# A change to a kernel

A Trainium2 kernel in raw Bass for eight cores. Each change is traced through the code before it is run; then its result is given, and at the end why.

## The inputs

From the reference program:

~~~python
kernel_name = 'mk_sandwich_d1_jaxref_1024_f8de48'
def setup_inputs(seed: int = 0):
    np.random.seed(seed)
    _w = jnp.asarray
    def _L0_attn_setup():
        import math
        import jax, jax.numpy as jnp
        import numpy as np
        NUM_HEAD = 16
        BLOCK_SIZE = 2048
        def get_slopes(n):
            def pow2(n):
                start = 2 ** (-2 ** (-(math.log2(n) - 3)))
                return [start * start ** i for i in range(n)]
            if math.log2(n).is_integer():
                return pow2(n)
            c = 2 ** math.floor(math.log2(n))
            return pow2(c) + get_slopes(2 * c)[0::2][:n - c]
        key = jax.random.key(seed)
        ks = jax.random.split(key, 5)
        B, T, C = (4, 2048, 1024)
        x = jax.random.normal(ks[0], (B, T, C), dtype=jnp.float32)
        Wq = 0.02 * jax.random.normal(ks[1], (C, C), dtype=jnp.float32)
        Wk = 0.02 * jax.random.normal(ks[2], (C, C), dtype=jnp.float32)
        Wv = 0.02 * jax.random.normal(ks[3], (C, C), dtype=jnp.float32)
        Wo = 0.02 * jax.random.normal(ks[4], (C, C), dtype=jnp.float32)
        return {'x': x, 'Wq': Wq, 'Wk': Wk, 'Wv': Wv, 'Wo': Wo}
    _L0_attn_in = _L0_attn_setup()
    def _L0_ffn_setup():
        import jax, jax.numpy as jnp
        import numpy as np
        E = 8
        TOP_K = 2
        LN_EPS = 1e-05
        def _layernorm(x, g, b):
            mu = jnp.mean(x, axis=-1, keepdims=True)
            var = jnp.var(x, axis=-1, keepdims=True)
            return (x - mu) * jax.lax.rsqrt(var + LN_EPS) * g + b
        key = jax.random.key(seed)
        ks = jax.random.split(key, 4)
        B, T, H, HF = (4, 2048, 1024, 2048)
        s_in = 1.0 / np.sqrt(H)
        s_hid = 1.0 / np.sqrt(HF)
        return {'x': jax.random.normal(ks[0], (B, T, H), dtype=jnp.float32), 'ln_g': jnp.ones((H,), dtype=jnp.float32), 'ln_b': jnp.zeros((H,), dtype=jnp.float32), 'rW': jax.random.normal(ks[1], (H, E), dtype=jnp.float32) * s_in, 'rb': jnp.zeros((E,), dtype=jnp.float32), 'W1': jax.random.normal(ks[2], (E, H, HF), dtype=jnp.float32) * s_in, 'b1': jnp.zeros((E, HF), dtype=jnp.float32), 'W2': jax.random.normal(ks[3], (E, HF, H), dtype=jnp.float32) * s_hid, 'b2': jnp.zeros((E, H), dtype=jnp.float32)}
    _L0_ffn_in = _L0_ffn_setup()
    _d = {
        "L0_attn_x": _L0_attn_in["x"],
        "L0_attn_Wq": _L0_attn_in["Wq"],
        "L0_attn_Wk": _L0_attn_in["Wk"],
        "L0_attn_Wv": _L0_attn_in["Wv"],
        "L0_attn_Wo": _L0_attn_in["Wo"],
        "L0_ffn_ln_g": _L0_ffn_in["ln_g"],
        "L0_ffn_ln_b": _L0_ffn_in["ln_b"],
        "L0_ffn_rW": _L0_ffn_in["rW"],
        "L0_ffn_rb": _L0_ffn_in["rb"],
        "L0_ffn_W1": _L0_ffn_in["W1"],
        "L0_ffn_b1": _L0_ffn_in["b1"],
        "L0_ffn_W2": _L0_ffn_in["W2"],
        "L0_ffn_b2": _L0_ffn_in["b2"],
    }
    _x0 = _d["L0_attn_x"]
    _d["L0_attn_x"] = jax.random.normal(jax.random.fold_in(jax.random.key(seed), 1), (8, 2048, 1024), dtype=_x0.dtype)
    del _x0
    return _d
~~~

## The kernel

This version passes the check below. Parts that the changes do not touch are left out, as marked.

~~~python
import math
import contextlib
import numpy as np
import concourse.bass as bass
import concourse.mybir as mybir
from concourse.bass_utils import run_bass_kernel_spmd
F32 = mybir.dt.float32
BF16 = mybir.dt.bfloat16
I32 = mybir.dt.int32
AF = mybir.ActivationFunctionType
ALU = mybir.AluOpType
AX = mybir.AxisListType.X
C = 1024
NH = 16
E = 8
HF = 2048
EPS = 1e-5
T = 2048
NC4 = 4
NPL = 23
BSZ = 256
TABR = 7 * 2048 + NPL * BSZ
SPARE = 256
KB = 1024
GRP = []
# ... lines 26 to 30 left out
NST = _f
NIT = NST + 2
NG = len(GRP)
STEP = [(g, kb) for g in range(NG) for kb in range(GRP[g][3])]
SUBW = [128, 256] + [512] * 6
PLN = 3
def _slopes(n):
    start = 2 ** (-(2 ** (-(math.log2(n) - 3))))
    return [start * start ** i for i in range(n)]
def _mask_counts():
    cnt, n = {}, 0
    for s, (g, kb) in enumerate(STEP):
        if kb >= 4 * GRP[g][0]:
            n += 1
            cnt[s] = n
    return cnt
class Plan:
# ... lines 48 to 94 left out
    def add(self, k):
        self.num[k] = len(self.unit)
        self.unit.append(k)
    def whole(self, it, k):
        self.add(k)
        npart = 4 if k[0] in "QKVO" else 1
        for i in range(npart):
            self.at[it].append((self.num[k], i, npart))
        self.end[it].append(self.num[k])
    def special(self, it, due):
        for d in sorted(due):
            if d[0] <= it:
                due.remove(d)
                kind, o = d[1]
                self.whole(it, d[1])
                if kind == "Z":
                    due.append([it + 3, ("R", o)])
                if kind == "R":
                    self.pos["e2"].setdefault(it + 2, []).append(o)
                    due.append([it + 3, ("P", o)])
                return
    def spread(self, c, p):
        o0 = 4 * (c - 1)
        t0 = 4 * (c + 1)
        if c == 0:
            return {0: [("V", t, 1) for t in range(4)] + [("X", 4)], 1: [("X", 5), ("V", 4, 0)],
                    2: [("X", 6), ("V", 4, 1)], 3: [("X", 7), ("V", 5, 0)], 4: [("V", 5, 1), ("V", 6, 0)],
                    5: [("V", 6, 1)], 6: [("V", 7, 0)], 7: [("V", 7, 1)]}[p]
        if c < 3:
            return {0: [("X", t0)],
                    1: [("X", t0 + 1), ("O", o0, 0), ("O", o0, 1)],
                    2: [("X", t0 + 2), ("V", t0, 0), ("V", t0, 1)],
# ... lines 127 to 131 left out
        if p in (1, 2, 4, 5):
            i = {1: 0, 2: 1, 4: 2, 5: 3}[p]
            return [("O", o0 + i, 0), ("O", o0 + i, 1)]
        return []
def build_core_program():
    nc = bass.Bass("TRN2", target_bir_lowering=False)
    def din(name, shape, dt):
        return nc.dram_tensor(name, shape, dt, kind="ExternalInput").ap()
    def dscr(name, shape, dt):
        return nc.dram_tensor(name, shape, dt, kind="Internal").ap()
# ... lines 142 to 145 left out
    wo_in = din("wo", [128, 8, 1024], F32)
    w1_in = din("w1", [E * 4 * 128, 4096], F32)
    w2_in = din("w2", [E * 4 * 128, 4096], F32)
    b1_in = din("b1h", [E * 128, 16], F32)
    b2_in = din("b2h", [E, C], F32)
# ... lines 151 to 156 left out
    y_out = nc.dram_tensor("y", [T, C], F32, kind="ExternalOutput").ap()
# ... lines 158 to 163 left out
    U = pl.unit
    N = pl.num
    MK = _mask_counts()
    slope = _slopes(NH)
    BLK = [p // 2 + (12 if p % 2 else 0) for p in range(NPL)]
    es = contextlib.ExitStack()
    with es:
        arena = es.enter_context(nc.sbuf_tensor("arena", [128, 208 * KB - 256], mybir.dt.uint8))
        base = nc.lookup_mloc(arena).addr
        def vt(name, shape, dt, off):
            return nc.alloc_sbuf_tensor_at(name, shape, dt, offset=base + off)
        WQ = vt("WQ", [128, 8192], BF16, 0)
        WK = vt("WK", [128, 8192], BF16, 16 * KB)
        WV = vt("WV", [128, 8192], BF16, 32 * KB)
        z1T = [vt("z1Ta", [128, 4096], BF16, 48 * KB), vt("z1Tb", [128, 4096], BF16, 56 * KB)]
        kT = vt("kT", [128, 16384], BF16, 64 * KB)
        VS = vt("VS", [128, 16384], BF16, 96 * KB)
        FS = vt("FS", [128, 1024], BF16, 128 * KB)
        WO = vt("WO", [128, 8192], BF16, 132 * KB)
# ... lines 183 to 187 left out
        zTr = vt("zTr", [128, 1024], BF16, 178 * KB)
        xr = vt("xr", [128, 1024], F32, 180 * KB)
        z1s = vt("z1s", [128, 1024], BF16, 184 * KB)
        at_ = [vt("at0", [128, 1024], F32, 186 * KB), vt("at1", [128, 1024], F32, 190 * KB)]
        xt_ = [vt("xt0", [128, 1024], F32, 194 * KB), vt("xt1", [128, 1024], F32, 198 * KB)]
        zt = vt("zt", [128, 1024], BF16, 202 * KB)
        CB = 204 * KB
        cst = vt("cstS", [128, 96], F32, CB)
        bfc = vt("bfcS", [128, 384], BF16, CB + 384)
        rwg = vt("rwg", [128, 64], BF16, CB + 1152)
        rwb = vt("rwb", [128, 64], BF16, CB + 1280)
        rbc = vt("rbc", [128, 8], F32, CB + 1408)
        rwf = vt("rwf", [128, 64], F32, CB + 1440)
        st1 = vt("st1", [128, 32], F32, CB + 1696)
        stO = vt("stO", [128, 64], F32, CB + 1824)
        rsc = vt("rsc", [128, 128], F32, CB + 2080)
        mrun = vt("mrun", [128, 8], BF16, CB + 2592)
        mcur = vt("mcur", [128, 32], BF16, CB + 2624)
        epsv = vt("epsv", [128, 2], F32, CB + 2688)
        posi = vt("posi", [128, 4], I32, CB + 2720)
        dat = vt("dat", [128, 8], F32, CB + 2752)
        xh = [vt("xh%d" % i, [128, 1024], F32, (148 + 4 * i) * KB) for i in range(4)]
        z1h = [vt("z1h%d" % i, [128, 1024], BF16, (132 + 2 * i) * KB) for i in range(5)]
        ta = [vt("ta%d" % i, [128, 1024], F32, (64 + 4 * i) * KB) for i in range(4)]
        tx = [vt("tx%d" % i, [128, 1024], F32, (80 + 4 * i) * KB) for i in range(4)]
        tz = [vt("tz%d" % i, [128, 1024], BF16, (96 + 2 * i) * KB) for i in range(4)]
        tzT = [vt("tzT%d" % i, [128, 1024], BF16, (104 + 2 * i) * KB) for i in range(4)]
        tst = vt("tst", [128, 128], F32, 112 * KB)
        trs = vt("trs", [128, 512], F32, 113 * KB)
        tpos = vt("tpos", [128, 8], I32, 115 * KB)
        tdat = vt("tdat", [128, 16], F32, 115 * KB + 64)
        xsc = vt("xsc", [128, 1024], F32, 116 * KB)
        W1s = [vt("W1a", [128, 16384], BF16, 0), vt("W1b", [128, 16384], BF16, 64 * KB)]
        W2s = [vt("W2a", [128, 16384], BF16, 32 * KB), vt("W2b", [128, 16384], BF16, 96 * KB)]
        yb = [vt("yb%d" % i, [128, 2048], F32, (132 + 8 * i) * KB) for i in range(2)]
        hT = vt("hT", [128, 4096], BF16, 148 * KB)
        b2s = [vt("b2a", [128, 1024], F32, 156 * KB), vt("b2b", [128, 1024], F32, 160 * KB)]
        zg = [vt("zg%d" % i, [128, 2048], BF16, (164 + 4 * i) * KB) for i in range(3)]
        zT = [vt("zTa", [128, 2048], BF16, 176 * KB), vt("zTb", [128, 2048], BF16, 180 * KB)]
        b1s = [vt("b1s%d" % i, [128, 16], F32, 186 * KB + 64 * i) for i in range(3)]
        lst = [vt("lst%d" % i, [128, 4], F32, 187 * KB + 32 * i) for i in range(6)]
        toki = [vt("toki%d" % i, [128, 2], I32, 188 * KB + 32 * i) for i in range(6)]
        idx = vt("idx", [128, 7 * NPL], I32, 189 * KB)
        fst = vt("fst", [128, 16 * 20], F32, 190 * KB)
        x1f = vt("x1f", [128, 16384], F32, 64 * KB)
        accf = vt("accf", [128, 16384], F32, 0)
# ... lines 234 to 244 left out
        PB = [es.enter_context(nc.psum_tensor("pb%d" % i, [128, 512], F32)) for i in range(8)]
        def pbf(i):
            return PB[i][:, :].bitcast(BF16)
        def ap(t, off, dims):
            a = t if isinstance(t, bass.AP) else t[:, :]
            return bass.AP(tensor=a.tensor, offset=a.offset + off, ap=[a.ap[0]] + dims)
        def sem(name):
            return es.enter_context(nc.semaphore(name))
        s_c, s_c2, s_small = sem("s_c"), sem("s_c2"), sem("s_small")
        s_init = sem("s_init")
        s_xh = [sem("s_xh%d" % i) for i in range(4)]
        s_x, s_st, s_rq, s_z1 = sem("s_x"), sem("s_st"), sem("s_rq"), sem("s_z1")
        s_wq, s_wk = [sem("s_wq%d" % i) for i in range(8)], [sem("s_wk%d" % i) for i in range(8)]
        s_wv, s_wo = [sem("s_wv0"), sem("s_wv1")], sem("s_wo")
        s_fu = sem("s_fu")
        s_f = [sem("s_f0"), sem("s_f1")]
        s_sc, s_ex, s_mk, s_pv = sem("s_sc"), sem("s_ex"), sem("s_mk"), sem("s_pv")
        s_dn, s_nm, s_rc, s_at = sem("s_dn"), sem("s_nm"), sem("s_rc"), sem("s_at")
        s_sa, s_r1, s_x1, s_sx, s_r2, s_u, s_z = (sem("s_sa"), sem("s_r1"), sem("s_x1"), sem("s_sx"), sem("s_r2"),
                                                  sem("s_u"), sem("s_z"))
        s_x0, s_x1s, s_us, s_zs = sem("s_x0"), sem("s_x1s"), sem("s_us"), sem("s_zs")
        s_m, s_d, s_e2, s_ps = sem("s_m"), sem("s_d"), sem("s_e2"), sem("s_ps")
        s_tab, s_ttab = [sem("s_tab0"), sem("s_tab1")], sem("s_ttab")
        s_dd = sem("s_dd")
        s_tx0 = [sem("s_tx0%d" % i) for i in range(4)]
        s_to, s_tsa, s_ta, s_tx, s_tsx, s_tr2, s_tu, s_tz_ = (sem("s_to"), sem("s_tsa"), sem("s_ta"), sem("s_tx"),
                                                             sem("s_tsx"), sem("s_tr2"), sem("s_tu"), sem("s_tz"))
        s_tzt, s_tze, s_trt, s_tlg, s_tm, s_td, s_te2, s_tp, s_tps = (
            sem("s_tzt"), sem("s_tze"), sem("s_trt"), sem("s_tlg"), sem("s_tm"), sem("s_td"), sem("s_te2"),
            sem("s_tp"), sem("s_tps"))
        s_idx = sem("s_idx")
        s_wf = [[sem("s_wf%d_%d" % (h, q)) for q in range(8)] for h in range(2)]
        s_ls = [sem("s_ls%d" % i) for i in range(6)]
        s_li = sem("s_li")
        s_zg = [sem("s_zg%d" % i) for i in range(3)]
        s_b1 = [sem("s_b1%d" % i) for i in range(3)]
        s_b2 = [sem("s_b20"), sem("s_b21")]
        s_t, s_te, s_h, s_ge, s_m2, s_ye, s_y, s_ad = (sem("s_t"), sem("s_te"), sem("s_h"), sem("s_ge"), sem("s_m2"),
                                                       sem("s_ye"), sem("s_y"), sem("s_ad"))
        s_x1l = [sem("s_x1l%d" % i) for i in range(4)]
        s_al = [sem("s_al%d" % i) for i in range(8)]
        s_fs, s_fr, s_fo, s_yo = sem("s_fs"), sem("s_fr"), sem("s_fo"), sem("s_yo")
        def evacuated(e, n):
            e.wait_ge(s_f[n % 2], n // 2 + 1)
        def off0(s):
            g, kb = STEP[s]
            return max(0, kb - 4 * GRP[g][0]) * 128
        block = es.enter_context(nc.Block())
        @block.sync
        def _(e):
            e.dma_start(out=xh[0][:, :], in_=x_in[0:128, :]).then_inc(s_xh[0], 16)
            e.dma_start(out=bfc[:, :], in_=bfc_in).then_inc(s_c, 16)
            e.dma_start(out=xh[1][:, :], in_=x_in[128:256, :]).then_inc(s_xh[1], 16)
            e.dma_start(out=FS[:, :], in_=f_in).then_inc(s_c2, 16)
            for t in range(2, 4):
                e.dma_start(out=xh[t][:, :], in_=x_in[t * 128:(t + 1) * 128, :]).then_inc(s_xh[t], 16)
            e.dma_start(out=cst[:, :], in_=cst_in).then_inc(s_c, 16)
            e.dma_start(out=rwf[:, :], in_=rw_in).then_inc(s_c2, 16)
            e.dma_start(out=xr[:, :], in_=x_in[512:640, :]).then_inc(s_x, 16)
            e.wait_ge(s_fu, N[("Q", 0, 1)] + 1)
            e.dma_start(out=tab, in_=tab0_in).then_inc(s_dd, 16)
            e.dma_start(out=zd[T:T + SPARE, :], in_=z0_in).then_inc(s_dd, 16)
            e.dma_start(out=accd[T:T + SPARE, :], in_=x_in[0:SPARE, :]).then_inc(s_dd, 16)
            for it in range(NIT + 6):
                for t in pl.pos["lns"].get(it + 4, []) if it else \
                        [t for k in range(5) for t in pl.pos["lns"].get(k, [])]:
                    e.wait_ge(s_z1, t)
                    e.dma_start(out=xr[:, :], in_=x_in[t * 128:(t + 1) * 128, :]).then_inc(s_x, 16)
                for o in pl.pos["sa"].get(it, []):
                    if o >= 2:
                        e.wait_ge(s_x1s, 16 * (o - 1))
                        e.wait_ge(s_u, o - 1)
                    e.dma_start(out=xt_[o % 2][:, :], in_=x_in[o * 128:(o + 1) * 128, :]).then_inc(s_x0, 16)
                for o in pl.pos["x1"].get(it - 1, []):
                    e.wait_ge(s_x1, o + 1)
                    e.dma_start(out=x1d[o * 128:(o + 1) * 128, :], in_=xt_[o % 2][:, :]).then_inc(s_x1s, 16)
                    e.wait_ge(s_x1s, 16 * (o + 1))
                for o in pl.pos["z"].get(it - 1, []):
                    e.wait_ge(s_u, o + 1)
                    e.dma_start(out=accd[o * 128:(o + 1) * 128, :], in_=at_[o % 2][:, :]).then_inc(s_us, 16)
                    e.wait_ge(s_z, o + 1)
                    e.dma_start(out=zd[o * 128:(o + 1) * 128, :], in_=zt[:, :]).then_inc(s_zs, 16)
                    e.wait_ge(s_us, 16 * (o + 1))
                    e.wait_ge(s_zs, 16 * (o + 1))
            e.wait_ge(s_sc, 2 * NST)
            for i in range(4):
                e.dma_start(out=tx[i][:, :], in_=x_in[(12 + i) * 128:(13 + i) * 128, :]).then_inc(s_tx0[i], 16)
            for i in range(4):
                o = 12 + i
                e.wait_ge(s_tx, i + 1)
                e.dma_start(out=x1d[o * 128:(o + 1) * 128, :], in_=tx[i][:, :]).then_inc(s_x1s, 16)
                e.wait_ge(s_tz_, i + 1)
                e.dma_start(out=zd[o * 128:(o + 1) * 128, :], in_=tz[i][:, :]).then_inc(s_zs, 16)
                e.wait_ge(s_tu, i + 1)
                e.dma_start(out=accd[o * 128:(o + 1) * 128, :], in_=ta[i][:, :]).then_inc(s_us, 16)
            e.wait_ge(s_x1s, 16 * 16)
            e.wait_ge(s_m2, 16 * 22)
            for k in range(4):
                e.dma_start(out=x1f[:, k * 4096:(k + 1) * 4096].rearrange("p (t c) -> p t c", t=4),
                            in_=x1d[k * 512:(k + 1) * 512, :].rearrange("(t p) c -> p t c", p=128)
                            ).then_inc(s_x1l[k], 16)
            e.wait_ge(s_m2, 16 * 23)
            e.wait_ge(s_ad, 32 * NPL)
            for k in range(8):
                e.dma_start(out=accf[:, k * 2048:(k + 1) * 2048].rearrange("p (t c) -> p t c", t=2),
                            in_=accd[k * 256:(k + 1) * 256, :].rearrange("(t p) c -> p t c", p=128)
                            ).then_inc(s_al[k], 16)
            for t in range(16):
                e.wait_ge(s_fo, t + 1)
                e.dma_start(out=y_out[t * 128:(t + 1) * 128, :], in_=accf[:, t * 1024:(t + 1) * 1024]
                            ).then_inc(s_yo, 16)
            e.wait_ge(s_yo, 16 * 16)
        @block.gpsimd
        def _(e):
            def wqk(dc):
                e.dma_start(out=WQ[:, dc * 1024:(dc + 1) * 1024], in_=wq_in[:, dc, :]).then_inc(s_wq[dc], 16)
                e.dma_start(out=WK[:, dc * 1024:(dc + 1) * 1024], in_=wk_in[:, dc, :]).then_inc(s_wk[dc], 16)
            last_w = e.to_reg(E * 512 - 1)
            last_b2 = e.to_reg(E - 1)
            wqk(0)
            for half in range(2):
                e.dma_start(out=WV[:, :].rearrange("p (cc d) -> p cc d", cc=8)[:, :, half * 512:(half + 1) * 512],
                            in_=wv_in[:, :, half * 512:(half + 1) * 512]).then_inc(s_wv[half], 16)
                if half == 0:
                    e.wait_ge(s_xh[3], 16)
                    wqk(1)
            for dc in range(2, 8):
                wqk(dc)
            for it in range(NIT + 6):
                if it == 10:
                    e.wait_ge(s_fu, N[("X", 4)] + 1)
                    e.dma_start(out=WO[:, :], in_=wo_in.rearrange("p cc d -> p (cc d)")).then_inc(s_wo, 16)
                for n in pl.end[it - 1] if 1 <= it <= NIT else []:
                    if U[n][0] == "P":
                        o = U[n][1]
                        if o == 0:
                            e.wait_ge(s_dd, 48)
                        e.wait_ge(s_ps, o + 1)
                        for k in range(2):
                            e.indirect_dma_start(
                                out=tab, out_offset=bass.IndirectOffsetOnAxis(
                                    posi[:, (o % 2) * 2 + k:(o % 2) * 2 + k + 1], 0),
                                in_=dat[:, (o % 2) * 4 + 2 * k:(o % 2) * 4 + 2 * k + 2], in_offset=None
                            ).then_inc(s_tab[o % 2], 16)
            e.wait_ge(s_fu, N[("K", 3, 7)] + 1)
            for q in range(4):
                e.dma_start(out=W1s[0][:, q * 4096:(q + 1) * 4096], in_=w1_in[q * 128:(q + 1) * 128, :]
                            ).then_inc(s_wf[0][q], 16)
            for q in range(4):
                e.dma_start(out=W2s[0][:, q * 4096:(q + 1) * 4096], in_=w2_in[q * 128:(q + 1) * 128, :]
                            ).then_inc(s_wf[0][4 + q], 16)
            e.wait_ge(s_tps, 1)
            for i in range(4):
                for k in range(2):
                    e.indirect_dma_start(
                        out=tab, out_offset=bass.IndirectOffsetOnAxis(tpos[:, k * 4 + i:k * 4 + i + 1], 0),
                        in_=tdat[:, (i * 2 + k) * 2:(i * 2 + k) * 2 + 2], in_offset=None).then_inc(s_ttab, 16)
            def list_gather(p):
                e.indirect_dma_start(out=lst[p % 6][:, :], out_offset=None, in_=tab4,
                                     in_offset=bass.IndirectOffsetOnAxis(idx[:, p:p + 1], 0)).then_inc(s_ls[p % 6], 16)
            def z_gather(p):
                e.wait_ge(s_li, p + 1)
                if p >= 3:
                    e.wait_ge(s_t, 2 * (p - 2))
                for i in range(2):
                    e.indirect_dma_start(out=zg[p % 3][:, i * 1024:(i + 1) * 1024], out_offset=None, in_=zd,
                                         in_offset=bass.IndirectOffsetOnAxis(toki[p % 6][:, i:i + 1], 0)).then_inc(s_zg[p % 3], 16)
            def b1_gather(p):
                if p >= 3:
                    e.wait_ge(s_ge, 16 * (p - 2))
                e.indirect_dma_start(out=b1s[p % 3][:, :], out_offset=None, in_=b1_in,
                                     in_offset=bass.IndirectOffsetOnAxis(idx[:, 6 * NPL + p:6 * NPL + p + 1], 0)).then_inc(s_b1[p % 3], 16)
            def b2_gather(p):
                if p >= 2:
                    e.wait_ge(s_y, p - 1)
                e.indirect_dma_start(out=b2s[p % 2][:, :], out_offset=None, in_=b2_in,
                                     in_offset=bass.IndirectOffsetOnAxis(idx[:, 5 * NPL + p:5 * NPL + p + 1], 0),
                                     bounds_check=last_b2, oob_is_err=False).then_inc(s_b2[p % 2], 16)
            def w_gather(p, q):
                h = p % 2
                if p >= 2:
                    if q < 4:
                        e.wait_ge(s_h, 16 * (p - 2) + 4 * (q + 1))
                    else:
                        e.wait_ge(s_m2, 16 * (p - 2) + 4 * (q - 3))
                src = w1_in if q < 4 else w2_in
                col = (1 + q % 4) * NPL + p
                dst = W1s[h] if q < 4 else W2s[h]
                e.indirect_dma_start(out=dst[:, (q % 4) * 4096:(q % 4 + 1) * 4096], out_offset=None, in_=src,
                                     in_offset=bass.IndirectOffsetOnAxis(idx[:, col:col + 1], 0),
                                     bounds_check=last_w, oob_is_err=False).then_inc(s_wf[h][q], 16)
            def y_scatter(p):
                e.wait_ge(s_y, p + 1)
                if p >= 1:
                    e.wait_ge(s_ad, 32 * p)
                for i in range(2):
                    e.indirect_dma_start(out=accd, out_offset=bass.IndirectOffsetOnAxis(toki[p % 6][:, i:i + 1], 0),
                                         in_=yb[p % 2][:, i * 1024:(i + 1) * 1024], in_offset=None,
                                         compute_op=ALU.add).then_inc(s_ad, 16)
# ... lines 444 to 453 left out
            z_gather(1)
            e.wait_ge(s_us, 16 * 16)
            e.wait_ge(s_x1s, 16 * 16)
            for q in range(8):
                w_gather(1, q)
# ... lines 459 to 477 left out
        def _(e):
            def unit_part(n, i, npart):
# ... lines 480 to 485 left out
                if kind == "X":
                    t = k[1]
                    e.wait_ge(s_z1, t + 1)
                    src = z1h[t] if t < 5 else z1s
                    for cc in range(8):
                        r = e.transpose(pbf(bk)[:, cc * 128:(cc + 1) * 128], src[:, cc * 128:(cc + 1) * 128], ident)
                elif kind in "QK":
                    c, dc = k[1], k[2]
                    W = WQ if kind == "Q" else WK
# ... lines 495 to 498 left out
                    for cc in range(lo, hi):
                        r = e.matmul(PB[bk][:, :], W[:, dc * 1024 + cc * 128:dc * 1024 + cc * 128 + 128],
                                     z1T[c % 2][:, cc * 512:(cc + 1) * 512], start=(cc == 0), stop=(cc == 7))
                elif kind == "V":
                    t, half = k[1], k[2]
                    c, j = t // 4, t % 4
# ... lines 505 to 507 left out
                    for cc in range(lo, hi):
                        r = e.matmul(PB[bk][:, :], z1T[c % 2][:, cc * 512 + j * 128:cc * 512 + j * 128 + 128],
                                     WV[:, cc * 1024 + half * 512:cc * 1024 + half * 512 + 512],
                                     start=(cc == 0), stop=(cc == 7))
                elif kind == "O":
                    o, half = k[1], k[2]
                    c, j = o // 4, o % 4
# ... lines 515 to 521 left out
                elif kind == "Z":
                    o = k[1]
                    e.wait_ge(s_z, o + 1)
                    for cc in range(8):
                        r = e.transpose(pbf(bk)[:, cc * 128:(cc + 1) * 128], zt[:, cc * 128:(cc + 1) * 128], ident)
# ... lines 527 to 541 left out
                if i == npart - 1:
                    r.then_inc(s_fu, 1)
            def scores(s):
                g, kb = STEP[s]
# ... lines 546 to 550 left out
                for hp in range(2):
# ... lines 552 to 554 left out
                    e.matmul(PB[2 * (s % 2) + hp][:, q0:512],
                             kT[r0:r0 + 64, p * 2048 + kb * 128:p * 2048 + kb * 128 + 128],
                             qT[g % 2][r0:r0 + 64, q0:512], start=True, stop=True,
                             tile_position=(r0, 0)).then_inc(s_sc, 1)
            def weighted(s):
                g, kb = STEP[s]
                c, p, f, kn = GRP[g]
                q0 = off0(s)
                if kb == 0 and g >= 1:
                    e.wait_ge(s_dn, g)
                    e.wait_ge(s_nm, g)
                if g == 0:
                    evacuated(e, N[("V", kb, 0)])
                if kb == 0 and c == 0 and p == 4:
                    for t in range(4):
                        evacuated(e, N[("V", t, 1)])
                if kb == 0 and c >= 1 and p == 0:
                    for t in range(4 * c, 4 * c + 4):
                        evacuated(e, N[("V", t, 0)])
# ... lines 574 to 592 left out
            for it in range(NIT):
                if it < NST:
                    scores(it)
                for (n, i, npart) in pl.at[it]:
# ... lines 597 to 601 left out
            def out_part(i, lo, hi):
                for cc in range(lo, hi):
                    for half in range(2):
                        r = e.matmul(PB[tbk[i][half]][:, :], aT[1][:, cc * 512 + i * 128:cc * 512 + i * 128 + 128],
                                     WO[:, cc * 1024 + half * 512:cc * 1024 + half * 512 + 512],
                                     start=(cc == 0), stop=(cc == 7))
                return r
            e.wait_ge(s_ex, 2 * NST)
            e.wait_ge(s_at, 31)
            out_part(0, 0, 7)
# ... lines 612 to 646 left out
                r = e.matmul(PB[3][:, i * 8:i * 8 + 8], cmask, mcur[:, i * 8:i * 8 + 8], start=False, stop=True)
            r.then_inc(s_tp, 1)
            def turn(p):
                e.wait_ge(s_zg[p % 3], 32 * (p // 3 + 1))
                for k in range(2):
                    if p >= 1:
                        e.wait_ge(s_te, 2 * (p - 1) + k + 1)
                    for j in range(4):
                        for i in range(2):
                            cc = 4 * k + j
                            r = e.transpose(pbf(6 + k)[:, j * 256 + i * 128:j * 256 + i * 128 + 128],
                                            zg[p % 3][:, i * 1024 + cc * 128:i * 1024 + cc * 128 + 128], ident)
                    r.then_inc(s_t, 1)
            e.wait_ge(s_tps, 1)
            turn(0)
            for p in range(NPL):
                h = p % 2
                e.wait_ge(s_te, 2 * (p + 1))
                for fc in range(16):
                    if fc % 4 == 0:
                        e.wait_ge(s_wf[h][fc // 4], 16 * (p // 2 + 1))
                    if 16 * p + fc >= 2:
                        e.wait_ge(s_ge, 16 * p + fc - 1)
                    for cc in range(8):
                        w0 = (fc // 4) * 4096 + cc * 512 + (fc % 4) * 128
                        r = e.matmul(PB[4 + fc % 2][:, 0:256], W1s[h][:, w0:w0 + 128],
                                     zT[h][:, cc * 256:(cc + 1) * 256], start=(cc == 0), stop=(cc == 7))
                    r.then_inc(s_h, 1)
                if p + 1 < NPL:
                    turn(p + 1)
                if p >= 1:
                    e.wait_ge(s_ye, 4 * p)
                for fc in range(16):
                    e.wait_ge(s_ge, 16 * p + fc + 1)
                    if fc % 4 == 0:
                        e.wait_ge(s_wf[h][4 + fc // 4], 16 * (p // 2 + 1))
                    for i in range(2):
                        for hs in range(2):
                            r = e.matmul(PB[2 * i + hs][:, :], hT[:, fc * 256 + i * 128:fc * 256 + i * 128 + 128],
                                         W2s[h][:, fc * 1024 + hs * 512:fc * 1024 + hs * 512 + 512],
                                         start=(fc == 0), stop=(fc == 15))
                    r.then_inc(s_m2, 1)
        @block.scalar
        def _(e):
            def rs(st, v, o):
                e.activation(st[:, o:o + 1], st[:, v:v + 1], AF.Ln, bias=epsv[:, 0:1], scale=1.0)
                e.drain()
                return e.activation(st[:, o + 1:o + 2], st[:, o:o + 1], AF.Exp, bias=0.0, scale=-0.5)
            def rs2(st, v, o):
                e.activation(st[:, o:o + 1], st[:, v:v + 1], AF.Ln, bias=epsv[:, 0:1], scale=1.0)
                e.drain()
                e.activation(st[:, o + 1:o + 2], st[:, o:o + 1], AF.Exp, bias=0.0, scale=-0.5)
                e.activation(st[:, o + 2:o + 3], st[:, o:o + 1], AF.Exp, bias=0.0, scale=-1.0)
                e.drain()
                e.activation(st[:, o + 3:o + 4], st[:, o + 2:o + 3], AF.Ln, bias=epsv[:, 1:2], scale=-EPS)
                e.drain()
                return e.activation(st[:, o + 4:o + 5], st[:, o + 3:o + 4], AF.Exp, bias=0.0, scale=-0.5)
            def ln_r(t):
                sp = st1[:, (t % 2) * 16:(t % 2) * 16 + 16]
                e.wait_ge(s_st, t + 1)
                rs(sp, 13, 14).then_inc(s_rq, 1)
# ... lines 708 to 710 left out
            for it in range(NIT + 20):
                if it < NST:
                    g, kb = STEP[it]
                    c, p, f, kn = GRP[g]
                    q0 = off0(it)
                    w = SUBW[p]
                    for hp in range(2):
                        h = 2 * p + hp
                        e.wait_ge(s_sc, 2 * it + hp + 1)
                        if it >= 4:
                            e.wait_ge(s_pv, it - 3)
# ... lines 722 to 727 left out
                for g in range(NG):
                    c, p, f, kn = GRP[g]
                    if f + kn + 1 == it:
                        e.wait_ge(s_pv, f + kn)
# ... lines 732 to 738 left out
                for n in pl.end[it] if it < NIT else []:
                    if U[n][0] == "O":
                        o, half = U[n][1], U[n][2]
                        e.wait_ge(s_fu, n + 1)
                        if o >= 2 and half == 0:
                            e.wait_ge(s_us, 16 * (o - 1))
                            e.wait_ge(s_z, o - 1)
                        e.copy(at_[o % 2][:, half * 512:(half + 1) * 512], PB[6 + n % 2][:, :]
                               ).then_inc(s_f[n % 2], 1)
                for t in pl.pos["lnr"].get(it, []):
# ... lines 749 to 759 left out
            def norm_in(i):
                st = tst[:, i * 32:i * 32 + 32]
                e.wait_ge(s_tsa, i + 1)
                rs(st, 13, 14)
                e.activation(st[:, 24:25], st[:, 12:13], AF.Copy, bias=0.0, scale=-1.0)
                e.drain()
                e.activation(st[:, 25:26], st[:, 24:25], AF.Copy, bias=0.0, scale=st[:, 15:16])
                e.drain()
                for half in range(2):
                    r = e.activation(ta[i][:, half * 512:(half + 1) * 512], PB[tbk[i][half]][:, :], AF.Identity,
                                     bias=st[:, 25:26], scale=st[:, 15:16])
                r.then_inc(s_ta, 1)
            def second(i):
                st = tst[:, i * 32:i * 32 + 32]
                e.wait_ge(s_tsx, i + 1)
                rs2(st, 17, 18).then_inc(s_tr2, 1)
            def evac_z(i):
                e.wait_ge(s_tzt, i + 1)
                e.copy(tzT[i][:, :], pbf(tbk[i][0])).then_inc(s_tze, 1)
            for j in range(7):
                if 0 <= j - 2 < 4:
                    evac_z(j - 2) if j - 2 < 0 else None
                if j < 4:
                    norm_in(j)
                if 0 <= j - 1 < 4:
                    second(j - 1)
                if 0 <= j - 2 < 4:
                    evac_z(j - 2)
            e.wait_ge(s_td, 1)
            e.activation(trs[:, 244:248], trs[:, 240:244], AF.Exp, bias=0.0, scale=1.0).then_inc(s_te2, 1)
            for p in range(NPL):
                e.wait_ge(s_b1[p % 3], 16 * (p // 3 + 1))
                if p >= 1:
                    e.wait_ge(s_m2, 16 * p)
                for fc in range(16):
                    e.wait_ge(s_h, 16 * p + fc + 1)
                    e.activation(hT[:, fc * 256:(fc + 1) * 256], PB[4 + fc % 2][:, 0:256], AF.Gelu,
                                 bias=b1s[p % 3][:, fc:fc + 1], scale=1.0).then_inc(s_ge, 1)
            for t in range(16):
                st = fst[:, t * 20:t * 20 + 20]
                e.wait_ge(s_fs, t + 1)
                rs(st, 13, 14)
                e.activation(st[:, 16:17], st[:, 12:13], AF.Copy, bias=0.0, scale=-1.0)
                e.drain()
                e.activation(st[:, 17:18], st[:, 16:17], AF.Copy, bias=0.0, scale=st[:, 15:16])
                e.drain()
                e.activation(accf[:, t * 1024:(t + 1) * 1024], accf[:, t * 1024:(t + 1) * 1024], AF.Identity,
                             bias=st[:, 17:18], scale=st[:, 15:16]).then_inc(s_fr, 1)
        @block.vector
        def _(e):
            def stats(st, so, do, b0, b1):
                e.bn_stats(st[:, so:so + 6], b0)
                e.bn_stats(st[:, so + 6:so + 12], b1)
                e.drain()
                return e.bn_aggr(st[:, do:do + 2], st[:, so:so + 12])
            def halves(b):
                return b[:, 0:512], b[:, 512:1024]
            def ln_s(t):
                sp = st1[:, (t % 2) * 16:(t % 2) * 16 + 16]
                xb = xh[t] if t < 4 else xr
                if t < 4:
                    e.wait_ge(s_xh[t], 16)
                else:
                    e.wait_ge(s_x, 16 * (t - 3))
                if t >= 2:
                    e.wait_ge(s_z1, t - 1)
                stats(sp, 0, 12, *halves(xb)).then_inc(s_st, 1)
            def ln_z(t):
                sp = st1[:, (t % 2) * 16:(t % 2) * 16 + 16]
                xb = xh[t] if t < 4 else xr
                zb = z1h[t] if t < 5 else z1s
                e.wait_ge(s_rq, t + 1)
                if t >= 6:
                    e.wait_ge(s_fu, N[("X", t - 1)] + 1)
                e.tensor_scalar(zb[:, :], xb[:, :], sp[:, 12:13], sp[:, 15:16], ALU.subtract, ALU.mult
                                ).then_inc(s_z1, 1)
            def top2(q, nt, logits, bc_rb, rel):
                def b3(off):
                    return ap(q, off, [[8, nt], [1, 8]])
                def col(off):
                    return ap(q, off, [[1, nt]])
                def spread(off):
                    return ap(q, off, [[1, nt], [0, 8]])
                rv = ap(rev, 0, [[0, nt], [1, 8]])
                s = 48 * nt
# ... lines 845 to 868 left out
            def picks(q, nt, tok, dt_):
                s = 48 * nt
                e.tensor_scalar(ap(q, s + 14 * nt, [[1, nt]]), ap(q, s + 13 * nt, [[1, nt]]), 1.0, None, ALU.add)
                e.drain()
                e.reciprocal(ap(q, s + 15 * nt, [[1, nt]]), ap(q, s + 14 * nt, [[1, nt]]))
                e.drain()
                e.tensor_copy(ap(dt_, 1, [[4, nt]]), ap(q, s + 15 * nt, [[1, nt]]))
                e.tensor_tensor(ap(dt_, 3, [[4, nt]]), ap(q, s + 15 * nt, [[1, nt]]), ap(q, s + 13 * nt, [[1, nt]]),
                                ALU.mult)
                e.tensor_copy(ap(dt_, 0, [[4, nt], [2, 2]]), ap(tok, 0, [[1, nt], [0, 2]]))
            def rows(q, nt, ranks, rel, pos):
                s = 48 * nt
                for k in range(2):
                    r = e.tensor_tensor(ap(q, (32 + 8 * k) * nt, [[8, nt], [1, 8]]), ranks,
                                        ap(q, (16 + 8 * k) * nt, [[8, nt], [1, 8]]), ALU.mult)
                if rel is not None:
                    r.then_inc(rel, 1)
                e.drain()
                e.reduce_sum(ap(q, s + 6 * nt, [[1, 2 * nt]]), ap(q, 32 * nt, [[8, 2 * nt], [1, 8]]), axis=AX)
                e.drain()
                return e.tensor_tensor(pos, ap(q, s + 6 * nt, [[1, 2 * nt]]), ap(q, s + 8 * nt, [[1, 2 * nt]]), ALU.add)
            def evac(n):
                k = U[n]
                kind = k[0]
                bk = 6 + n % 2
                e.wait_ge(s_fu, n + 1)
                if kind == "X":
                    t = k[1]
                    c, j = t // 4, t % 4
                    e.tensor_copy(ap(z1T[c % 2], j * 128, [[512, 8], [1, 128]]),
                                  pbf(bk).rearrange("p (cc t) -> p cc t", cc=8)).then_inc(s_f[n % 2], 1)
                elif kind == "Q":
                    c, dc = k[1], k[2]
                    e.tensor_copy(qT[(8 * c + dc) % 2][:, :], PB[bk][:, :]).then_inc(s_f[n % 2], 1)
                elif kind == "K":
                    c, dc = k[1], k[2]
                    e.tensor_copy(kT[:, dc * 2048 + c * 512:dc * 2048 + c * 512 + 512], PB[bk][:, :]
                                  ).then_inc(s_f[n % 2], 1)
                elif kind == "V":
                    t, half = k[1], k[2]
                    if n < pl.nhead:
                        e.wait_ge(s_c2, 32)
                    e.tensor_tensor(VS[:, t * 1024 + half * 512:t * 1024 + half * 512 + 512],
                                    PB[bk][:, :], FS[:, half * 512:half * 512 + 512], ALU.mult
                                    ).then_inc(s_f[n % 2], 1)
                elif kind == "C":
                    e.tensor_tensor(rbc[:, :], PB[bk][:, 0:8], rbrow, ALU.add).then_inc(s_f[n % 2], 1)
                elif kind == "Z":
# ... lines 917 to 955 left out
            for it in range(NIT + 20):
# ... lines 957 to 974 left out
                for o in pl.pos["sa"].get(it, []):
                    evacuated(e, N[("O", o, 0)])
                    evacuated(e, N[("O", o, 1)])
                    if o >= 2:
                        e.wait_ge(s_r2, o - 1)
                    stats(stO[:, (o % 2) * 32:(o % 2) * 32 + 32], 0, 12, *halves(at_[o % 2])).then_inc(s_sa, 1)
                for o in pl.pos["x1"].get(it, []):
                    st = stO[:, (o % 2) * 32:(o % 2) * 32 + 32]
# ... lines 983 to 986 left out
                    e.drain()
                    e.tensor_tensor(xt_[o % 2][:, :], at_[o % 2][:, :], xt_[o % 2][:, :], ALU.add).then_inc(s_x1, 1)
                    e.drain()
                for o in pl.pos["sx"].get(it, []):
                    stats(stO[:, (o % 2) * 32:(o % 2) * 32 + 32], 0, 16, *halves(xt_[o % 2])).then_inc(s_sx, 1)
                for o in pl.pos["u"].get(it, []):
                    st = stO[:, (o % 2) * 32:(o % 2) * 32 + 32]
                    e.wait_ge(s_r2, o + 1)
                    e.tensor_scalar(at_[o % 2][:, :], xt_[o % 2][:, :], st[:, 16:17], st[:, 19:20],
                                    ALU.subtract, ALU.mult).then_inc(s_u, 1)
                    e.drain()
                for o in pl.pos["z"].get(it, []):
                    st = stO[:, (o % 2) * 32:(o % 2) * 32 + 32]
                    if o >= 1:
                        e.wait_ge(s_fu, N[("Z", o - 1)] + 1)
                        e.wait_ge(s_zs, 16 * o)
                    e.tensor_scalar(zt[:, :], at_[o % 2][:, :], st[:, 22:23], None, ALU.mult).then_inc(s_z, 1)
                for g in range(NG):
                    c, p, f, kn = GRP[g]
                    if f + kn + 2 == it:
                        if p == 0 and c >= 2:
                            e.wait_ge(s_fu, N[("O", 4 * (c - 2) + 3, 1)] + 1)
                        if p < PLN:
                            e.wait_ge(s_dn, g + 1)
# ... lines 1011 to 1018 left out
            def t_stats(i):
                e.wait_ge(s_to, i + 1)
                stats(tst[:, i * 32:i * 32 + 32], 0, 12, PB[tbk[i][0]][:, :], PB[tbk[i][1]][:, :]).then_inc(s_tsa, 1)
            def t_x1(i):
                st = tst[:, i * 32:i * 32 + 32]
                e.wait_ge(s_ta, i + 1)
                e.wait_ge(s_tx0[i], 16)
                e.tensor_tensor(tx[i][:, :], ta[i][:, :], tx[i][:, :], ALU.add).then_inc(s_tx, 1)
                e.drain()
                stats(st, 0, 16, *halves(tx[i])).then_inc(s_tsx, 1)
            def t_z(i):
                st = tst[:, i * 32:i * 32 + 32]
                e.wait_ge(s_tr2, i + 1)
                e.tensor_scalar(ta[i][:, :], tx[i][:, :], st[:, 16:17], st[:, 19:20], ALU.subtract, ALU.mult
                                ).then_inc(s_tu, 1)
                e.drain()
                e.tensor_scalar(tz[i][:, :], ta[i][:, :], st[:, 22:23], None, ALU.mult).then_inc(s_tz_, 1)
# ... lines 1036 to 1100 left out
            def tokens(p):
                e.wait_ge(s_ls[p % 6], 16 * (p // 6 + 1))
                if p >= 6:
                    e.wait_ge(s_ad, 32 * (p - 5))
                e.tensor_copy(toki[p % 6][:, :], ap(lst[p % 6], 0, [[2, 2]])).then_inc(s_li, 1)
            def turned(p):
                for k in range(2):
                    e.wait_ge(s_t, 2 * p + k + 1)
                    for j in range(4):
                        cc = 4 * k + j
                        r = e.tensor_scalar(zT[p % 2][:, cc * 256:(cc + 1) * 256], pbf(6 + k)[:, j * 256:(j + 1) * 256],
                                            gcol[:, cc:cc + 1], bcol[:, cc:cc + 1], ALU.mult, ALU.add)
                    r.then_inc(s_te, 1)
# ... lines 1114 to 1116 left out
            for p in range(NPL):
# ... lines 1118 to 1123 left out
                for i in range(2):
                    for hs in range(2):
                        y0 = i * 1024 + hs * 512
                        e.tensor_tensor(yb[p % 2][:, y0:y0 + 512], PB[2 * i + hs][:, :],
                                        b2s[p % 2][:, hs * 512:(hs + 1) * 512], ALU.add).then_inc(s_ye, 1)
                e.drain()
                for i in range(2):
# ... lines 1131 to 1147 left out
def _host_consts():
    import ml_dtypes
    BF = ml_dtypes.bfloat16
# ... lines 1151 to 1171 left out
    def f32(a):
        return np.asarray(a, np.float32)
    def by_col(w):
        return np.ascontiguousarray(f32(w).reshape(8, 128, 8, 128).transpose(1, 2, 0, 3).reshape(128, 8, 1024))
    def by_row(w):
        return np.ascontiguousarray(f32(w).reshape(8, 128, 1024).transpose(1, 0, 2))
# ... lines 1178 to 1197 left out
~~~

## The check

Each version is built for the chip and then run in the instruction-level simulator with its race detector on. The run must end, and the outputs must be finite and agree with the reference within bounds. A version can fail by a data race, a semaphore race, a deadlock, NaN or inf, wrong values, a read of memory that it has not written, or a refusal by the build. The simulator fills memory that was never written with NaN and refuses most reads of bytes that still belong to an earlier tile. The race detector takes semaphore waits and drains, with what follows from them, as order. Queue order serves between TensorE's matmuls and transposes, except in the row-tile case below; on another engine it does not order a compute instruction's write after an earlier compute instruction's read, whatever the distance. It also counts as data races, when nothing orders them, two engines on one PSUM bank and 32-partition quadrant, reads included; two matmuls from different row tiles of one tiling mode into one bank and quadrant; and two Pool instructions in which different Q7 cores both read or both write the same 16 partitions, the cores being counted from each operand's start partition. A wait on an engine's compute instruction covers its earlier compute instructions. Most reads of SBUF or PSUM bytes last written under another tensor's name are refused, padding included.

## Change 1, to the kernel above

~~~diff
--- before.py
+++ after.py
@@ -209,7 +209,7 @@
         xh = [vt("xh%d" % i, [128, 1024], F32, (148 + 4 * i) * KB) for i in range(4)]
         z1h = [vt("z1h%d" % i, [128, 1024], BF16, (132 + 2 * i) * KB) for i in range(5)]
         ta = [vt("ta%d" % i, [128, 1024], F32, (64 + 4 * i) * KB) for i in range(4)]
-        tx = [vt("tx%d" % i, [128, 1024], F32, (80 + 4 * i) * KB) for i in range(4)]
+        tx = [xt_[0], xt_[1], xr, at_[0]]
         tz = [vt("tz%d" % i, [128, 1024], BF16, (96 + 2 * i) * KB) for i in range(4)]
         tzT = [vt("tzT%d" % i, [128, 1024], BF16, (104 + 2 * i) * KB) for i in range(4)]
         tst = vt("tst", [128, 128], F32, 112 * KB)
@@ -286,6 +286,8 @@
         s_fs, s_fr, s_fo, s_yo = sem("s_fs"), sem("s_fr"), sem("s_fo"), sem("s_yo")
         def evacuated(e, n):
             e.wait_ge(s_f[n % 2], n // 2 + 1)
+        def hslot(fc):
+            return 256 * (fc // 2 % 2)
         def off0(s):
             g, kb = STEP[s]
             return max(0, kb - 4 * GRP[g][0]) * 128
@@ -326,7 +328,11 @@
                     e.dma_start(out=zd[o * 128:(o + 1) * 128, :], in_=zt[:, :]).then_inc(s_zs, 16)
                     e.wait_ge(s_us, 16 * (o + 1))
                     e.wait_ge(s_zs, 16 * (o + 1))
-            e.wait_ge(s_sc, 2 * NST)
+            e.wait_ge(s_u, 12)
+            e.wait_ge(s_us, 16 * 12)
+            e.wait_ge(s_x1s, 16 * 12)
+            e.wait_ge(s_z, 12)
+            e.wait_ge(s_z1, 16)
             for i in range(4):
                 e.dma_start(out=tx[i][:, :], in_=x_in[(12 + i) * 128:(13 + i) * 128, :]).then_inc(s_tx0[i], 16)
             for i in range(4):
@@ -370,7 +376,28 @@
                     wqk(1)
             for dc in range(2, 8):
                 wqk(dc)
+            def first_w1(q):
+                e.dma_start(out=W1s[0][:, q * 4096:(q + 1) * 4096], in_=w1_in[q * 128:(q + 1) * 128, :]
+                            ).then_inc(s_wf[0][q], 16)
+            def first_w2(q):
+                e.dma_start(out=W2s[0][:, q * 4096:(q + 1) * 4096], in_=w2_in[q * 128:(q + 1) * 128, :]
+                            ).then_inc(s_wf[0][4 + q], 16)
+            it_c3 = GRP[24][2]
             for it in range(NIT + 6):
+                if it == it_c3 + 4:
+                    e.wait_ge(s_fu, N[("K", 3, 0)] + 1)
+                    e.wait_ge(s_fu, N[("V", 15, 1)] + 1)
+                    for q in range(3):
+                        first_w2(q)
+                if it == it_c3 + 16 * 2 + 4:
+                    e.wait_ge(s_fu, N[("K", 3, 3)] + 1)
+                    first_w1(0)
+                    first_w1(2)
+                if it == it_c3 + 16 * 6 + 4:
+                    e.wait_ge(s_fu, N[("K", 3, 7)] + 1)
+                    first_w1(1)
+                    first_w1(3)
+                    first_w2(3)
                 if it == 10:
                     e.wait_ge(s_fu, N[("X", 4)] + 1)
                     e.dma_start(out=WO[:, :], in_=wo_in.rearrange("p cc d -> p (cc d)")).then_inc(s_wo, 16)
@@ -386,13 +413,6 @@
                                     posi[:, (o % 2) * 2 + k:(o % 2) * 2 + k + 1], 0),
                                 in_=dat[:, (o % 2) * 4 + 2 * k:(o % 2) * 4 + 2 * k + 2], in_offset=None
                             ).then_inc(s_tab[o % 2], 16)
-            e.wait_ge(s_fu, N[("K", 3, 7)] + 1)
-            for q in range(4):
-                e.dma_start(out=W1s[0][:, q * 4096:(q + 1) * 4096], in_=w1_in[q * 128:(q + 1) * 128, :]
-                            ).then_inc(s_wf[0][q], 16)
-            for q in range(4):
-                e.dma_start(out=W2s[0][:, q * 4096:(q + 1) * 4096], in_=w2_in[q * 128:(q + 1) * 128, :]
-                            ).then_inc(s_wf[0][4 + q], 16)
             e.wait_ge(s_tps, 1)
             for i in range(4):
                 for k in range(2):
@@ -665,11 +685,11 @@
                 for fc in range(16):
                     if fc % 4 == 0:
                         e.wait_ge(s_wf[h][fc // 4], 16 * (p // 2 + 1))
-                    if 16 * p + fc >= 2:
-                        e.wait_ge(s_ge, 16 * p + fc - 1)
+                    if 16 * p + fc >= 4:
+                        e.wait_ge(s_ge, 16 * p + fc - 3)
                     for cc in range(8):
                         w0 = (fc // 4) * 4096 + cc * 512 + (fc % 4) * 128
-                        r = e.matmul(PB[4 + fc % 2][:, 0:256], W1s[h][:, w0:w0 + 128],
+                        r = e.matmul(PB[4 + fc % 2][:, hslot(fc):hslot(fc) + 256], W1s[h][:, w0:w0 + 128],
                                      zT[h][:, cc * 256:(cc + 1) * 256], start=(cc == 0), stop=(cc == 7))
                     r.then_inc(s_h, 1)
                 if p + 1 < NPL:
@@ -793,7 +813,7 @@
                     e.wait_ge(s_m2, 16 * p)
                 for fc in range(16):
                     e.wait_ge(s_h, 16 * p + fc + 1)
-                    e.activation(hT[:, fc * 256:(fc + 1) * 256], PB[4 + fc % 2][:, 0:256], AF.Gelu,
+                    e.activation(hT[:, fc * 256:(fc + 1) * 256], PB[4 + fc % 2][:, hslot(fc):hslot(fc) + 256], AF.Gelu,
                                  bias=b1s[p % 3][:, fc:fc + 1], scale=1.0).then_inc(s_ge, 1)
             for t in range(16):
                 st = fst[:, t * 20:t * 20 + 20]
~~~

### Trace

1. Hunks, in order.
 - `tx` changes from four buffers at 80..96 KiB to `[xt_[0], xt_[1], xr, at_[0]]` (194, 198, 180, 186 KiB).
 - `hslot(fc)` is new: 0,0,256,256 repeating with period 4.
 - The sync tail wait `s_sc, 2 * NST` is replaced by `s_u` 12, `s_us` 192, `s_x1s` 192, `s_z` 12 and `s_z1` 16.
 - The Pool loads of the first expert into `W1s[0]` and `W2s[0]` move into the iteration loop at three points, and the later block is removed.
 - PE first layer: the wait on `s_ge` falls from `16p+fc-1` to `16p+fc-3`, and the output becomes `PB[4 + fc % 2][:, hslot(fc):hslot(fc) + 256]`.
 - The Gelu input on ACT uses the same slice.

2. `tx` reuse: are the old users finished when the sync loads land?
 - `xt_[0]` and `xt_[1]` last serve o=10 and o=11. Vector reads them for `u`, counted by `s_u` 12; their store to `x1d` is counted by `s_x1s` 192.
 - `at_[0]` last serves o=10. The `accd` store is counted by `s_us` 192, and the Vector read for `zt` by `s_z` 12.
 - `xr` is read by `ln_z` up to t=15, counted by `s_z1` 16, and `ln_s` comes earlier on the same engine.
 The tail tokens 12..15 take their attention output from `PB[tbk[i][half]]`, not from `at_`. The load side closes. Names are kept, and each `tx[i]` is written by DMA (`s_tx0[i]`) before Vector reads it.

3. What lies over the new `tx` places later? `zT[1]` covers 180..184 KiB, the bytes of `xr`. `b1s`, `lst`, `toki` and `idx` cover 186..190 KiB, the bytes of `at_[0]`. The store `out=x1d[...], in_=tx[i][:, :]` reads those bytes until `s_x1s` reaches 256. On Pool, `e.wait_ge(s_x1s, 16 * 16)` stands after `z_gather(1)`, so neither that gather nor `turn(1)` has it in front through the printed lines. The list, index and b1 loads belong to lines 444 to 453 or other omitted lines, so their waits are not visible. The Trainium skill's page on DMA states that completion is not FIFO per issuing engine. This is a possible race over `xr` and `at_[0]`, undecided by the printed lines.

4. Removal of the `s_sc` wait: it protected `kT` at 80..96 KiB from the `tx` loads. No `tx` buffer is there now. `ta` at 64 KiB is written by ACT in `norm_in` after `s_tsa`, which follows `s_to`, a PE increment after the last scores. Nothing printed loses its cover.

5. Early `first_w2`, q=0..2. Each piece is 4096 bf16 = 8 KiB, so the bytes are 32..40, 40..48 (both `WV`) and 48..56 (`z1T[0]`). Waits: `K,3,0` and `V,15,1`. `z1T[0]` is used by c=0 and c=2, while c=3 reads `z1T[1]` at 56..64. PE matmuls complete in program order (the skill's TensorE page), so the count covers all units numbered below. Whether every c=2 unit and V unit is numbered below rests on partly omitted scheduling lines; `V(15,1)` is the last V tile by name, and nothing printed contradicts it.

6. Early `first_w1`: q=0 covers WQ dc 0..3 (0..8 KiB) and q=2 covers WK dc 0..3 (16..24 KiB), after `K,3,3`. q=1 and q=3 cover dc 4..7 after `K,3,7`, together with W2 q=3 over `z1T[1]`. The old code used `K,3,7` as cover for all of WQ, which implies Q numbered before K at dc 7; the same order at dc 3 is in omitted lines. Semaphore counts: each `s_wf[0][q]` still gets 16 once before p=2 adds another, matching `16 * (p // 2 + 1)`. The waits are on PE units, and PE has no printed wait on these loads before the expert phase, so no cycle shows.

7. First layer of the experts, by hand for p=0.
 - fc=0: bank 4, columns 0..255; `s_h` becomes 1.
 - fc=1: bank 5, columns 0..255; `s_h` becomes 2.
 - fc=2: bank 4, columns 256..511. `16 * p + fc >= 4` is false, so there is no `s_ge` wait, and `fc % 4 == 0` is false, so there is no weight wait either.
 - fc=3: bank 5, columns 256..511, likewise no wait.
 - fc=4: bank 4, columns 0..255, wait `s_ge >= 1`.
 Bytes are safe: slot reuse comes four steps later and the Gelu of fc-4 is counted. Accumulation is also safe, since group fc-2 has closed before `start=(cc == 0)` clears the bank's bits.

8. Is the bank itself safe? ACT for fc=0 waits `s_h >= 1` and reads `PB[4][:, 0:256]`. PE for fc=2 writes `PB[4][:, 256:512]` on all 128 partitions. ACT's completion is `s_ge` 1, which PE first awaits at fc=4. PE's fc=2 start depends on nothing ACT does to fc=0, and ACT's read depends only on fc=0's matmul. The two are unordered on one bank and all four quadrants. The skill's PSUM page says disjoint columns of one bank still collide for TensorE write against ScalarE read.

9. Middle trip, p=5, fc=8: bank 4, columns 0..255, wait `s_ge >= 85`, meaning Gelus through fc=4. The Gelu of fc=6 (completion 87) reads bank 4 columns 256..511 and is not awaited. Last trip, p=22, fc=15: wait 364, meaning through fc=11; the Gelu of fc=13 in bank 5 is open. Only the first trips of each p after the first are ordered, because the second layer waits for `s_ge` 16p+16. The old wait, `16p+fc-1`, counted the Gelu of fc-2, exactly the last reader of the bank.

10. Weighing. The bank conflict of step 8 has no ordering wait in either direction, so it holds on every schedule from p=0 on. The aliasing of step 3 would, if met, also be a data race and earlier. Deadlock, semaphore counts and byte contents show no failure. The forecast is a race report, most surely between the matmul of fc=2 and the Gelu of fc=0 in bank 4.

Verdict before the run: it fails with a data race (chance of passing: 3 in 100).

### Result

The version failed with a data race.

~~~text
RaceCondition: Single-core race (core 0)
WRITE(idx_139) without proper synchronization with prior op READ(at0_65) that updates s_x1s to 256, but this WRITE only waited on s_x1s >= 192. The prior op is SDMA packets on HWDGE queue of SP (qSPDynamicHW) engines 0,1,2,3,4,5,6,7,8,9,10,11,12,13,14,15 (#84 on engine 0).
Prior Instruction I-349 :  SP DMACopy out=[dt.float32@x1d_set+1966080:[[1024, 128], [1, 1024]]] in=[dt.float32@at0_65_set:[[1024, 128], [1, 1024]]] queue=qSPDynamicHW mode=Copy oob_is_err=True cce_op=AluOpType.bypass single_packet=False ant_dge_precooked=True  update:S[s_x1s]+=16
Current Instruction I-18098 : DVE TensorScalarPtr out=[dt.int32@idx_139_set:[[161, 128], [1, 23]]] in=[dt.float32@xsc_109_set+512:[[1024, 128], [1, 23]], 1024, dt.float32@xsc_109_set+544:[[1024, 128], [1, 23]]] op0=AluOpType.mult reverse0=False op1=AluOpType.add reverse1=False apply_transpose=False is_tensor_scalar_addr=False is_scalar_tensor_tensor=True is_tensor_tensor_scan=False negate_second_output=False 
~~~

## Trying a fix

Step 3: DVE's `idx_139` write at 189 KiB overlaps `at0_65`, read by the store raising `s_x1s` to 256; DVE knew only 192. A wait in `t_z(3)` also covers `xr` under `zT[1]`. Step 8's separate bank conflict needs pairs of `fc` per bank.

~~~diff
--- before.py
+++ after.py
@@ -288,5 +288,5 @@
             e.wait_ge(s_f[n % 2], n // 2 + 1)
         def hslot(fc):
-            return 256 * (fc // 2 % 2)
+            return 256 * (fc % 2)
         def off0(s):
             g, kb = STEP[s]
@@ -686,9 +686,9 @@
                     if fc % 4 == 0:
                         e.wait_ge(s_wf[h][fc // 4], 16 * (p // 2 + 1))
-                    if 16 * p + fc >= 4:
-                        e.wait_ge(s_ge, 16 * p + fc - 3)
+                    if fc % 2 == 0 and 16 * p + fc >= 4:
+                        e.wait_ge(s_ge, 16 * p + fc - 2)
                     for cc in range(8):
                         w0 = (fc // 4) * 4096 + cc * 512 + (fc % 4) * 128
-                        r = e.matmul(PB[4 + fc % 2][:, hslot(fc):hslot(fc) + 256], W1s[h][:, w0:w0 + 128],
+                        r = e.matmul(PB[4 + fc // 2 % 2][:, hslot(fc):hslot(fc) + 256], W1s[h][:, w0:w0 + 128],
                                      zT[h][:, cc * 256:(cc + 1) * 256], start=(cc == 0), stop=(cc == 7))
                     r.then_inc(s_h, 1)
@@ -813,6 +813,6 @@
                     e.wait_ge(s_m2, 16 * p)
                 for fc in range(16):
-                    e.wait_ge(s_h, 16 * p + fc + 1)
-                    e.activation(hT[:, fc * 256:(fc + 1) * 256], PB[4 + fc % 2][:, hslot(fc):hslot(fc) + 256], AF.Gelu,
+                    e.wait_ge(s_h, 16 * p + fc + 2 - fc % 2)
+                    e.activation(hT[:, fc * 256:(fc + 1) * 256], PB[4 + fc // 2 % 2][:, hslot(fc):hslot(fc) + 256], AF.Gelu,
                                  bias=b1s[p % 3][:, fc:fc + 1], scale=1.0).then_inc(s_ge, 1)
             for t in range(16):
@@ -1054,4 +1054,6 @@
                 e.drain()
                 e.tensor_scalar(tz[i][:, :], ta[i][:, :], st[:, 22:23], None, ALU.mult).then_inc(s_tz_, 1)
+                if i == 3:
+                    e.wait_ge(s_x1s, 16 * 16)
             for j in range(6):
                 if j < 4:
~~~

Vector passes 256 before writing `idx` or `zT[1]`; the last `x1d` store needs only `s_tx` 4 and earlier tail counts, so no cycle shows. Gelu waits for both matmul groups of its bank, and PE reuses that bank after both Gelus, while the other bank can be filled. All four half-bank slots remain. The remaining risk is a left-out early user or a call order of `t_z` other than the likely one. Chance of passing: 85 in 100.

The patched version passed the check.

The pass bears out both repairs together; neither hunk was tested alone, and the patched version was not run on a chip. The patch cures the alias. The bank pairing meets the bank rule and keeps four slots, but the first Gelu of a pair now waits for the second group. Vector gives up overlap with the last `x1d` stores. That the wait comes before the left-out `idx` write and calls of `turned` rested on left-out calls.

## Why change 1 failed

The rule that decides the case: a compute write needs a wait that covers a sync DMA's earlier read of the same bytes. The check takes only waits and drains as order here, and the Trainium skill's page on DMA says that only the full count shows the transfer finished. In the kernel before the change, `tx` lay at 80 to 96 KiB, so no tail store read the bytes of `idx` or `zT[1]`. A chip has the same hazard: the store could send `idx` bytes into `x1d`. How often was not run.

The trace in hindsight. The main cause forecast was not the reported one: step 10's "most surely between the matmul of fc=2 and the Gelu of fc=0" named the bank, while the run reported the overlap of step 3. Step 3 had found that overlap and the missing 256, but left it undecided on omitted lines. Its "index" among the "loads" is false: a Vector TensorScalarPtr writes `idx`.

The PSUM conflict of steps 8 and 9 stands by the code and the skill's PSUM page; waits 85 and 364 recount correctly. No run reported it, and the patched version removes it by pairing two `fc` per bank with new waits. That version keeps `xr` as `tx[2]` under `zT[1]` and orders it by the new wait in `t_z(3)`. Steps 5 and 6 rested on omitted scheduling lines.

To carry over. When a buffer list is moved onto older names, compare its bytes with every later tensor there, and ask whether waits order each write to that tensor, on whichever engine, after the last use of the new user, not only after the old user's.
